# A change to a kernel

A Trainium2 kernel in raw Bass. Each change is traced through the code before it is run; then its result is given, and at the end why.

## The inputs

From the reference program:

~~~python
kernel_name = 'mk_cond_seq_d4_seqx_r4_b946c6'
~~~

The reference program's inputs, by name, type and shape:

~~~text
x: float32 [4, 512, 256]
cond_1024: float32 [4, 256]
L0_cond_norm1_w: float32 [256]
L0_cond_film1_w: float32 [256, 512]
L0_cond_film1_b: float32 [512]
L0_cond_q_w: float32 [256, 256]
L0_cond_q_b: float32 [256]
L0_cond_k_w: float32 [256, 256]
L0_cond_k_b: float32 [256]
L0_cond_v_w: float32 [256, 256]
L0_cond_v_b: float32 [256]
L0_cond_proj_w: float32 [256, 256]
L0_cond_proj_b: float32 [256]
L0_cond_norm2_w: float32 [256]
L0_cond_film2_w: float32 [256, 512]
L0_cond_film2_b: float32 [512]
L0_cond_mlp_w1: float32 [256, 1024]
L0_cond_mlp_b1: float32 [1024]
L0_cond_mlp_w2: float32 [1024, 256]
L0_cond_mlp_b2: float32 [256]
L1_cond_mat_qkv_w: float32 [768, 256]
L1_cond_q_bias: float32 [256]
L1_cond_v_bias: float32 [256]
L1_cond_scale_mul: float32 [1, 16, 1, 1]
L1_cond_proj_w: float32 [256, 256]
L1_cond_proj_b: float32 [256]
L1_cond_ada_w: float32 [1536, 256]
L1_cond_ada_b: float32 [1536]
L1_cond_fc1_w: float32 [1024, 256]
L1_cond_fc1_b: float32 [1024]
L1_cond_fc2_w: float32 [256, 1024]
L1_cond_fc2_b: float32 [256]
L2_cond_Wqkv: float32 [256, 768]
L2_cond_bqkv: float32 [768]
L2_cond_Wproj: float32 [256, 256]
L2_cond_bproj: float32 [256]
L2_cond_W1: float32 [256, 1024]
L2_cond_b1: float32 [1024]
L2_cond_W2: float32 [1024, 256]
L2_cond_b2: float32 [256]
L2_cond_Wt: float32 [256, 1536]
L2_cond_bt: float32 [1536]
L2_cond_g1: float32 [256]
L2_cond_be1: float32 [256]
L2_cond_g2: float32 [256]
L2_cond_be2: float32 [256]
L3_cond_ln_g: float32 [256]
L3_cond_ln_b: float32 [256]
L3_cond_Wg: float32 [256, 256]
L3_cond_bg: float32 [256]
L3_cond_Wb: float32 [256, 256]
L3_cond_bb: float32 [256]
L3_cond_Wqkv: float32 [768, 256]
L3_cond_bqkv: float32 [768]
L3_cond_Wp: float32 [256, 256]
L3_cond_bp: float32 [256]
L3_cond_W1: float32 [1024, 256]
L3_cond_b1: float32 [1024]
L3_cond_W2: float32 [256, 1024]
L3_cond_b2: float32 [256]
~~~

## The kernel

This version passes the check below. Parts that the changes do not touch are left out, as marked.

~~~python
from contextlib import ExitStack
import concourse.bass as bass
from concourse import mybir
F32 = mybir.dt.float32
F32R = mybir.dt.float32r
ALU = mybir.AluOpType
ACT = mybir.ActivationFunctionType
AX_X = mybir.AxisListType.X
LAYERS, BATCH, TOK, DIM, HID = 4, 4, 512, 256, 1024
HEADS, HD = 16, 16
P = 128
CH = DIM // P
TT = TOK // P
MT = HID // P
UNITS = HEADS // 4
JOBS = LAYERS * BATCH
TICKS = UNITS * TT
STAT, NORM = 6, 8
LEAD = 6
RING = 4
SBANKS = 3
PROBS = 8
BLK = 64
KS = 3 * HD
EPS = (1e-6, 1e-6, 1e-5, 1e-5)
SCALE = (DIM ** -0.5, 1.0, HD ** -0.5, 1.0)
C_Q, C_K, C_V, C_B1, C_MB, C_G, C_BE, N_COL = 0, 2, 4, 6, 14, 22, 26, 30
R_PB, R_FB, R_LB, POST_ROWS = 0, DIM, 2 * DIM, 3 * DIM
GATE_ROWS = 2 * DIM
LAYER_ROWS = POST_ROWS + GATE_ROWS
R_QK, R_SM, HEAD_ROWS = 0, 2 * DIM, 2 * DIM + HEADS
def layer(j):
    return j // BATCH
def batch(j):
    return j % BATCH
def multi(j):
    return layer(j) > 0
def prep(j):
    at = {t: [] for t in range(TICKS)}
    if j >= JOBS:
        return at
    at[0] += [("hT1", j, c) for c in range(CH)]
    if layer(j) == 1:
        at[2] += [("qktok", j, 0), ("qktok", j, 1)]
        at[3] += [("qkss", j, 0), ("qktok", j, 2), ("qkss", j, 1)]
        at[4] += [("qktok", j, 3), ("qkss", j, 2)]
        at[5] += [("qkss", j, 3), ("qkroot", j, 0), ("v", j, 0)]
        at[6] += [("qkrs", j, 0), ("qknorm", j, 0), ("qknorm", j, 1), ("v", j, 1)]
        at[6] += [("qknorm", j, 2), ("qknorm", j, 3)]
        at[7] += [(x, j, i) for i in range(2) for x in "qk"] + [("stack", UNITS * j, 0)]
    else:
        at[2] += [("q", j, 0)]
        at[3] += [("k", j, 0)]
        at[4] += [("q", j, 1)]
        at[5] += [("k", j, 1)]
        at[6] += [("v", j, 0), ("stack", UNITS * j, 0)]
        at[7] += [("v", j, 1)]
    at[9] += [("stack", UNITS * j + 1, 0)]
    at[12] += [("stack", UNITS * j + 2, 0)]
    return at
def post(j):
    at = {t: [] for t in range(TICKS)}
    if multi(j):
        at[1] += [("oT1", j, c) for c in range(TT)]
        at[2] += [("oT2", j, c) for c in range(CH)]
        at[3] += [("proj", j, 0)]
        at[4] += [("proj", j, 1)]
        at[5] += [("stat2", j, 0)]
        at[6] += [("norm2", j, 0)]
    if layer(j) < LAYERS - 1:
        at[7] += [("hT2", j, c) for c in range(CH)]
        for m, t in enumerate((8, 8, 9, 9, 10, 10, 11, 11)):
            at[t] += [("fc1", j, m)]
        at[10] += [("gelu", j, 0)]
        at[12] += [("gelu", j, 1)]
        for t in range(TT):
            at[12 + t] += [("fc2", j, t)]
    else:
        for t in range(TT):
            at[7 + t] += [("final", j, t)]
            at[10 + t] += [("store", j, t)]
    return at
def spread(main, rest):
    out, n = [], 0
    for i, step in enumerate(main):
        out.append(step)
        upto = len(rest) * (i + 1) // len(main)
        out += rest[n:upto]
        n = upto
    return out + rest[n:]
def single_window(w):
    j, n = w - 1, w + 1
    hT2, fc1, fc2 = [], [], []
# ... lines 94 to 96 left out
        fc2 = [("fc2", j, t) for t in range(TT)]
# ... lines 98 to 105 left out
    av = [("av0", w, 0), ("av0", w, 1)]
    proj = [("proj", w, 0), ("proj", w, 1)]
# ... lines 108 to 129 left out
    steps[i:i] = [split[1], load[2]]
    steps += [split[2], ("vones", n, 0)] + av + [("qktok", n, 0), ("qktok", n, 1)] + proj
    steps += [("qkss", n, 0), ("qktok", n, 2), ("qkss", n, 1), ("qktok", n, 3), ("qkss", n, 2), ("qkss", n, 3)]
    steps += [("qkroot", n, 0), ("v", n, 0)] + stats + [("qkrs", n, 0), ("v", n, 1)] + fc2[:1]
    steps += [("qknorm", n, t) for t in range(TT)] + norms + [(x, n, i) for i in range(2) for x in "qk"]
    steps += [("stack", u, 0), ("stack", u + 1, 0), ("stack", u + 2, 0)] + fc2[1:]
    steps += [("max", u, i) for i in range(16)]
    steps += [("max", u + 1, i) for i in range(4)] + [("shift", u, 0)] + [("max", u + 1, i) for i in range(4, 8)]
    return steps
def multi_window(w):
    before, after = post(w - 1), prep(w + 1)
    plan, last = [], layer(w) == LAYERS - 1
    for t in range(TICKS):
        g, c = divmod(t, TT)
        rest = after[t] + before[t] if t in (2, 3) else before[t] + after[t]
        if w + 2 < JOBS and t in (STAT, NORM):
            rest.append(("stat1" if t == STAT else "norm1", w + 2, 0))
        if t == 0:
            rest = [("stack", UNITS * w + 3, 0)] + rest
# ... lines 149 to 157 left out
            if batch(w) == 2 and t in (10, 12, 14):
                rest.append(("split_qkv", n, (t - 10) // 2))
        if batch(w) == 1:
            if t == 1:
                rest.append(("split_wp", layer(w), 0))
            if t in (3, 5, 7, 9) and not last:
                rest.append(("split_w1", layer(w), (t - 3) // 2))
        v = t + LEAD
        u = UNITS * w + v // TT
        maxima = [("max", u, 4 * (v % TT) + n) for n in range(4)] if u < UNITS * JOBS else []
        shift = []
        if v % TT == 0 and UNITS * w + v // TT - 1 < UNITS * JOBS:
            if last:
                shift = [("shift", u - 1, 0)]
            else:
                rest = rest[:len(rest) // 2] + [("shift", u - 1, 0)] + rest[len(rest) // 2:]
        s = [("scores", UNITS * w + g, 4 * c + n) for n in range(4)]
        if t > 0:
            av = [("av", UNITS * w + (t - 1) // TT, (t - 1) % TT)]
        else:
            av = [("av", UNITS * w - 1, TT - 1)] if w > BATCH else []
        m = maxima
        if any(step[0] == "gelu" for step in rest):
            n = rest.index(next(step for step in rest if step[0] == "gelu")) + 1
            plan += s[:2] + m[:1] + shift + s[2:] + m[1:2] + rest[:n] + m[2:3] + av + m[3:] + rest[n:]
        else:
            plan += spread(m[:1] + s[:2] + shift + m[1:2] + av + m[2:3] + s[2:] + m[3:], rest)
        if t in (8, 10, 12) and batch(w) == 2 and not last:
            plan.append(("load_qkv", layer(w) + 1, (t - 8) // 2))
        if t == 15 and batch(w) == 0:
            plan.append(("load_wp", layer(w), 0))
            if not last:
                plan.append(("load_w2", layer(w), 0))
        if t in (1, 3, 5, 7) and batch(w) == 1 and not last:
            plan.append(("load_w1", layer(w), t // 2))
        if t == 15 and batch(w) == 1 and not last and mod_rows(layer(w) + 1) > 1:
# ... lines 194 to 199 left out
def mod_rows(l):
    return 2 if l < LAYERS - 1 else 1
def plan_steps():
    plan = [("load_mod", 0, 0)] + [("load_qkv", 0, n) for n in range(3)] + [("load_mod", 0, 1), ("load_wp", 0, 0)]
    plan += [("load_w1", 0, n) for n in range(4)] + [("load_w2", 0, 0), ("stat1", 0, 0), ("norm1", 0, 0)]
    plan += [("modrow", 0, 0), ("mod", 0, 0)] + [("split_qkv", 0, n) for n in range(3)]
    plan += [s for t in range(TICKS) for s in prep(0)[t] if s[0] not in ("stack", "v")]
    plan += [("load_mod", 1, 0), ("stat1", 1, 0), ("norm1", 1, 0)]
    for w in range(BATCH):
        steps = single_window(w)
        if w == 0:
            i = steps.index(("mod", 0, 1))
            steps[i:i] = [("headscale", 1, 0), ("load_gate", 1, 0)]
        if w in (1, 2):
            steps = [("modrow", 1, w - 1)] + steps + [("mod", 1, w - 1), ("load_mod", w, 2 - w)]
        plan += steps
        if w == 2:
            plan.append(("load_qkv", 1, 0))
    for w in range(BATCH, JOBS):
        plan += multi_window(w)
    plan.append(("av", UNITS * JOBS - 1, TT - 1))
    for steps in post(JOBS - 1).values():
        plan += steps
    return plan
PLAN = plan_steps()
RINGED = ("hT1", "v", "qktok", "q", "k", "max", "shift", "oT1", "oT2", "proj", "hT2", "fc1",
          "fc2", "gate", "modrow", "mod", "pT0", "av0")
NTH, USE, USES = {}, {}, []
_count = {}
for _s in PLAN:
    _count[_s[0]] = _count.get(_s[0], 0) + 1
    NTH[_s] = _count[_s[0]]
    if _s[0] in RINGED:
        USE[_s] = len(USES)
        USES.append(_s)
TMP_BEFORE, _last = {}, {}
for _s in PLAN:
    if _s[0] in ("proj", "fc2"):
        _tiles = (2 * _s[2], 2 * _s[2] + 1) if _s[0] == "proj" else (_s[2],)
        TMP_BEFORE[_s] = sorted({_last[t] for t in _tiles if t in _last})
        _last.update({t: _s for t in _tiles})
PIECES = [s for s in PLAN if s[0].startswith("split")]
CUTS = [s for s in PLAN if s[0] in ("hT1", "hT2", "oT2", "av0")]
def nth(kind, a, i=0):
    return NTH[(kind, a, i)]
def use(kind, a, i=0):
    return USE[(kind, a, i)] + 1
def cond_blocks_kernel(nc, x, cond, cols, rows, wqkv, wp, w1, w2, wmod, wgate, out):
    x_v = x.rearrange("b (t p) d -> p b t d", p=P)
    out_v = out.rearrange("b (t p) d -> p b t d", p=P)
    with ExitStack() as ctx:
        def sb(name, shape, dt=F32):
            return ctx.enter_context(nc.sbuf_tensor(name, shape, dt))
        def sem(name):
            return ctx.enter_context(nc.semaphore(name))
        X = sb("X", [P, BATCH * TT, DIM])
# ... lines 256 to 289 left out
        qh = sb("qh", [P, 2, TOK], F32R)
        ql = sb("ql", [P, 2, TOK], F32R)
        kh = sb("kh", [P, 2, TOK], F32R)
        kl = sb("kl", [P, 2, TOK], F32R)
        SQ = [sb(f"SQ{i}", [P, 2, TOK], F32R) for i in range(4)]
        SK = [sb(f"SK{i}", [P, 2, TOK], F32R) for i in range(4)]
        VW = HEADS * (HD + 1)
        V = [sb(f"V{i}", [P, TT, VW + 16]) for i in range(2)]
        probs = sb("probs", [P, PROBS, TOK])
# ... lines 299 to 306 left out
        rstd = sb("rstd", [P, 2, TT])
        mhalf = sb("mhalf", [P, TT])
        ss = sb("ss", [P, TT, 2 * HEADS])
        rs = sb("rs", [P, TT, 2 * HEADS])
        rcp = sb("rcp", [P, 2, HEADS])
        nm0 = sb("nm0", [P, TT])
        nb0 = sb("nb0", [P, TT])
        sum0 = sb("sum0", [P, TT])
        rc0 = sb("rc0", [P, TT])
        ST = [ctx.enter_context(nc.psum_tensor(f"ST{i}", [P, TOK], F32)) for i in range(SBANKS)]
        AVB = ctx.enter_context(nc.psum_tensor("AVB", [P, TOK], F32))
        ring = [ctx.enter_context(nc.psum_tensor(f"ring{i}", [P, TOK], F32)) for i in range(RING)]
        def bank(kind, a, i=0):
            return ring[USE[(kind, a, i)] % RING]
        kinds = sorted({s[0] for s in PLAN if not s[0].startswith("load") and s[0] not in ("stack", "store")})
        done = {k: sem("done_" + k) for k in kinds}
        pe_ring = sem("pe_ring")
        pe_scores = sem("pe_scores")
        pe_av = sem("pe_av")
        pe_s0 = sem("pe_s0")
        unit_out = sem("unit_out")
        hi_ready = sem("hi_ready")
        sq_ready = sem("sq_ready")
        hi_in = {k: sem("hi_" + k) for k in ("hT1", "hT2", "oT2", "av0")}
        w_hi = sem("w_hi")
        rstd1, rstd2 = sem("rstd1"), sem("rstd2")
        ss_ready = sem("ss_ready")
        nb_ready = sem("nb_ready")
        exp0 = sem("exp0")
        y1, y2 = sem("y1"), sem("y2")
# ... lines 337 to 349 left out
        gates_ready = sem("gates_ready")
        final_dve = sem("final_dve")
        first_in = [sem(f"first_in{n}") for n in range(sum(s[1] == 0 for s in PIECES))]
        def STACK_IN(u):
            return 16 * 12 * ((u - UNITS * BATCH) // 4 + 1)
        def SHIFT_IN(u):
            return 16 * 2 * ((u - UNITS * BATCH) // 2 + 1)
        def slot_free(eng, u):
            if u - 4 >= UNITS * BATCH:
                eng.wait_ge(pe_scores, nth("scores", u - 4, 4 * TT - 1))
        def unit_job(u):
            return u // UNITS
        def wcond(l):
            return condS if l in (1, 2) else condT
        parts_of = {"split_qkv": (wqkv_h, wqkv_l), "split_wp": (wp_h, wp_l), "split_w1": (w1_h, w1_l)}
        def piece(kind, a, i):
            if a == 0:
                return gT[:, PIECES.index((kind, a, i)), :].rearrange("p (c n) -> p c n", c=CH)
            return raw[:, :, :]
        def whole(act, kind, a, i):
            n = CUTS.index((kind, a, i))
            if n >= 2:
                act.wait_ge(done[CUTS[n - 2][0]], nth(*CUTS[n - 2]))
            return full[:, n % 2, :]
        block = ctx.enter_context(nc.Block())
        @block.sync
        def _(sp):
# ... lines 377 to 379 left out
            for kind, a, i in PLAN:
                if kind in ("load_qkv", "load_wp", "load_w1"):
# ... lines 382 to 386 left out
                    got = raw_in if a > 0 else first_in[n]
                    sp.dma_start(piece(*step), src.rearrange("(c p) n -> p c n", p=P)).then_inc(got, 16)
                    if kind == "load_wp":
                        if a > 0:
                            sp.wait_ge(y2, nth("fc2", a * BATCH - 1, TT - 1))
                        r = a * LAYER_ROWS
                        sp.dma_start(rowp[:, :], rows[r:r + POST_ROWS].partition_broadcast(P)).then_inc(in_rowp, 16)
# ... lines 394 to 399 left out
                elif kind == "load_w2":
                    if a > 0:
                        sp.wait_ge(pe_ring, use("fc2", a * BATCH - 1, TT - 1))
                    sp.dma_start(w2_s[:, :, :], w2[a].rearrange("(m p) n -> p m n", p=P)).then_inc(in_w2, 16)
                elif kind == "load_mod":
                    if a > 0 and i == 0:
                        sp.wait_ge(pe_ring, use("modrow", a - 1, mod_rows(a - 1) - 1 if a > 1 else 0))
                    elif a > 0:
                        sp.wait_ge(pe_ring, use("modrow", a, 0))
                    dst = wgate_s if (a, i) == (0, 1) else wmod_s
                    src = wmod[a, :, 2 * DIM * i:2 * DIM * (i + 1)]
                    sp.dma_start(dst[:, :, :], src.rearrange("(c p) n -> p c n", p=P)).then_inc(in_mod[i], 16)
                elif kind == "load_gate":
                    if a > 1:
                        sp.wait_ge(pe_ring, use("gate", a * BATCH - 1))
                        sp.wait_ge(done["gate"], nth("gate", a * BATCH - 1))
                    else:
                        sp.wait_ge(pe_ring, use("modrow", 0, 1))
                    sp.dma_start(wgate_s[:, :, :], wgate[a - 1].rearrange("(c p) n -> p c n", p=P)).then_inc(in_gate, 16)
                    r = a * LAYER_ROWS + POST_ROWS
# ... lines 420 to 432 left out
                elif kind == "shift":
                    sp.wait_ge(done["shift"], nth("shift", a))
                    for par in range(2):
                        d = SQ[a % 4][BLK * par + KS:BLK * par + KS + 1, :, :]
# ... lines 437 to 447 left out
                        sp.wait_ge(done["final"], nth("final", a, 0) + i // 2)
                    sp.dma_start(out_v[:, batch(a), i], tok2[:, i, :]).then_inc(out_sem, 16)
            sp.wait_ge(out_sem, 16 * BATCH * TT)
        @block.tensor
        def _(pe):
            def claim(kind, a, i):
                n = USE[(kind, a, i)]
                if n >= RING:
                    k, b, m = USES[n - RING]
                    pe.wait_ge({"proj": y1, "fc2": y2}.get(k, hi_in.get(k, done[k])), nth(k, b, m))
                return ring[n % RING]
            def product(out, stationary, moving, first, last):
                (sh, sl), (mh, ml) = stationary, moving
                pe.matmul(out, sh, mh, start=first, stop=False)
                pe.matmul(out, sh, ml, start=False, stop=False)
                return pe.matmul(out, sl, mh, start=False, stop=last)
            pe.wait_ge(const_ready, 1)
            for kind, a, i in PLAN:
                o = claim(kind, a, i) if kind in RINGED else None
# ... lines 467 to 478 left out
                elif kind == "mod":
                    pe.wait_ge(done["modrow"], nth("modrow", a, i))
                    for m in range(4):
                        mm = pe.transpose(o[:, BATCH * m:BATCH * (m + 1)], mrow[:, m * P:(m + 1) * P],
# ... lines 483 to 507 left out
                    if layer(a) == 1:
                        pe.wait_ge(done["qknorm"], nth("qknorm", a, TT - 1))
                        for t in range(TT):
                            mm = pe.transpose(o[:, t * P:(t + 1) * P], qk[:, t, off:off + P], ident[:, :])
                    else:
                        for c in range(CH):
                            mm = product(o[:, :], [w[:, c, off:off + P] for w in (wqkv_h, wqkv_l)],
                                         [h[:, c, :] for h in (hT_h, hT_l)], c == 0, c == CH - 1)
                elif kind == "max":
                    if i == 0:
                        pe.wait_ge(stacked[a % 4], STACK_IN(a))
                    n, c = i % 4, i // 4
                    r = BLK * (n % 2)
                    mm = pe.matmul(o[:, :], SQ[a % 4][r:r + KS, n // 2, c * P:(c + 1) * P],
                                   SK[a % 4][r:r + KS, n // 2, :], start=True, stop=True)
                elif kind == "shift":
                    pe.wait_ge(done["max"], nth("max", a, 15))
                    mm = pe.transpose(o[0:16, 0:P], m16[:, a % 2, :], ident[:, :])
                elif kind == "scores":
                    t, c, n = nth("scores", a, i) - 1, i // 4, i % 4
                    if i == 0:
                        pe.wait_ge(shifted[a % 2], SHIFT_IN(a))
                    if t >= SBANKS:
                        pe.wait_ge(done["scores"], t + 1 - SBANKS)
                    else:
                        pe.wait_ge(exp0, BATCH * TT)
                    r = BLK * (n % 2)
                    mm = pe.matmul(ST[t % SBANKS][:, :], SK[a % 4][r:r + KS + 1, n // 2, c * P:(c + 1) * P],
                                   SQ[a % 4][r:r + KS + 1, n // 2, :], start=True, stop=True)
                    mm.then_inc(pe_scores, 1)
                    continue
                elif kind == "av":
                    j, g = divmod(a, UNITS)
                    t = nth("av", a, i) - 1
                    if i == 0:
                        pe.wait_ge(done["v"], nth("v", j, 1))
                        if t > 0:
                            pe.wait_ge(unit_out, t // TT)
                    for n in range(4):
                        pe.wait_ge(done["scores"], 4 * t + n + 1)
                        h = 4 * g + n
                        mm = pe.matmul(AVB[32 * n:32 * n + 32, :], V[j % 2][:, i, (HD + 1) * h:(HD + 1) * h + 32],
                                       probs[:, (4 * t + n) % PROBS, :],
                                       start=(i == 0), stop=(i == TT - 1))
                    mm.then_inc(pe_av, 1)
                    continue
                elif kind == "scores0":
                    t = nth("scores0", a, i) - 1
                    if i == 0:
                        pe.wait_ge(done["q"], nth("q", a, 1))
                        pe.wait_ge(done["k"], nth("k", a, 1))
                    if t >= SBANKS:
                        pe.wait_ge(exp0, t + 1 - SBANKS)
                    for c in range(CH):
                        mm = product(ST[t % SBANKS][:, :], [x[:, c, i * P:(i + 1) * P] for x in (qh, ql)],
                                     [x[:, c, :] for x in (kh, kl)], c == 0, c == CH - 1)
                    mm.then_inc(pe_s0, 1)
                    continue
                elif kind == "pT0":
                    pe.wait_ge(done["soft0"], nth("soft0", a, i))
                    for t in range(TT):
                        mm = pe.transpose(o[:, t * P:(t + 1) * P], probs[:, i, t * P:(t + 1) * P], ident[:, :])
                elif kind == "av0":
                    pe.wait_ge(done["pT0"], nth("pT0", a, TT - 1))
                    pe.wait_ge(done["v"], nth("v", a, 1))
                    for t in range(TT):
                        mm = pe.matmul(o[:, :], V[a % 2][:, t, i * P:(i + 1) * P], oU[:, t, :],
# ... lines 575 to 583 left out
                elif kind == "proj":
                    if multi(a):
                        pe.wait_ge(done["oT2"], nth("oT2", a, CH - 1))
                    else:
                        pe.wait_ge(done["av0"], nth("av0", a, 1))
                    pe.wait_ge(done["split_wp"], nth("split_wp", layer(a)))
                    for t in range(2):
# ... lines 591 to 601 left out
                elif kind == "fc2":
                    pe.wait_ge(in_w2, 16 * (layer(a) + 1))
                    for m in range(MT):
                        if m % (MT // 2) == 0:
                            pe.wait_ge(done["gelu"], nth("gelu", a, m // (MT // 2)))
                        mm = pe.matmul(o[:, 0:DIM], gT[:, m, i * P:(i + 1) * P], w2_s[:, m, :],
                                       start=(m == 0), stop=(m == MT - 1))
                if mm is not None:
                    mm.then_inc(pe_ring, 1)
        @block.scalar
        def _(act):
            act.wait_ge(cond_in, 16)
            act.activation(condE[:, :, :], condT[:, :, :], ACT.Exp, scale=-1.0).then_inc(e_ready, 1)
            act.wait_ge(cols_in, 16)
            for kind, a, i in PLAN:
                if kind.startswith("split"):
                    hi = parts_of[kind][0]
                    n = PIECES.index((kind, a, i))
                    got = first_in[n] if a == 0 else raw_in
                    act.wait_ge(got, 16 if a == 0 else 16 * (n + 1 - len(first_in)))
                    if a > 0:
                        last = {"split_qkv": ("v", a * BATCH - 1, 1), "split_wp": ("proj", a * BATCH - 1, 1),
                                "split_w1": ("fc1", a * BATCH - 1, MT - 1)}[kind]
                        act.wait_ge(pe_ring, use(*last))
                    act.activation(hi[:, :, DIM * i:DIM * (i + 1)], piece(kind, a, i), ACT.Copy).then_inc(w_hi, 1)
                elif kind == "headscale":
                    act.wait_ge(clip_ready, 1)
                    act.activation(smrow[:, :], smrow[:, :], ACT.Exp).then_inc(done[kind], 1)
                elif kind == "modrow":
                    act.wait_ge(pe_ring, use(kind, a, i))
                    if i > 0 or a > 0:
                        act.wait_ge(pe_ring, use("mod", a, 0) if i > 0 else use("mod", a - 1, mod_rows(a - 1) - 1))
                    act.activation(mrow[:, :], bank(kind, a, i)[0:BATCH, :], ACT.Copy
                                   ).then_inc(done[kind], 1)
                elif kind in ("hT1", "hT2"):
                    l, b, second = layer(a), batch(a), kind == "hT2"
                    act.wait_ge(pe_ring, use(kind, a, i))
                    act.wait_ge(done["mod"], nth("mod", l, min(int(second), mod_rows(l) - 1)))
                    n = 2 * second + i
                    if not second and a > 0 and i == 0:
                        act.wait_ge(pe_ring, use("v", a - 1, 1))
                    if second and i == 0:
                        act.wait_ge(pe_ring, use("proj", a, 1))
                        if a > 0:
                            act.wait_ge(pe_ring, use("fc1", a - 1, MT - 1))
                    hi = postT_h if second else hT_h
                    for dst in (whole(act, kind, a, i), hi[:, i, :]):
                        ins = act.activation(dst, bank(kind, a, i)[:, :], ACT.Identity,
                                             bias=modb[:, l % 2, n, b:b + 1], scale=mods[:, l % 2, n, b:b + 1])
                    ins.then_inc(hi_in[kind], 1)
                elif kind == "v":
                    act.wait_ge(pe_ring, use(kind, a, i))
                    if i == 0 and a >= 2:
                        if multi(a - 2):
                            act.wait_ge(pe_av, nth("av", UNITS * (a - 1) - 1, TT - 1))
                        else:
                            act.wait_ge(pe_ring, use("av0", a - 2, 1))
                    src = bank(kind, a, i)
                    if multi(a):
# ... lines 661 to 678 left out
                    act.activation(rs[:, :, :], ss[:, :, :], ACT.Sqrt).then_inc(done[kind], 1)
                elif kind in ("q", "k"):
                    l = layer(a)
                    act.wait_ge(pe_ring, use(kind, a, i))
                    col = (C_Q if kind == "q" else C_K) + i
                    if a > BATCH:
                        for g in range(UNITS):
                            act.wait_ge(stacked[g], STACK_IN(UNITS * (a - 1) + g))
                    elif a > 0:
                        act.wait_ge(pe_s0, nth("scores0", a - 1, TT - 1))
                    hi = qh if kind == "q" else kh
                    if l == 1:
                        act.activation(hi[:, i, :], bank(kind, a, i)[:, :], ACT.Copy).then_inc(hi_ready, 1)
                    else:
                        act.activation(hi[:, i, :], bank(kind, a, i)[:, :], ACT.Identity,
                                       bias=colv[:, l, col:col + 1]).then_inc(hi_ready, 1)
                elif kind == "scores":
                    n = nth("scores", a, i) - 1
                    act.wait_ge(pe_scores, n + 1)
                    if n >= PROBS:
                        act.wait_ge(pe_av, (n - PROBS) // 4 + 1)
                    elif n == 0:
                        act.wait_ge(pe_ring, use("pT0", BATCH - 1, TT - 1))
                    act.activation(probs[:, n % PROBS, :], ST[n % SBANKS][:, :], ACT.Exp,
                                   scale=SCALE[layer(unit_job(a))]).then_inc(done["scores"], 1)
                elif kind == "scores0":
                    t = nth("scores0", a, i) - 1
                    act.wait_ge(nb_ready, t + 1)
                    if t >= TT:
                        act.wait_ge(pe_ring, use("pT0", a - 1, i))
                        act.wait_ge(done["soft0"], nth("soft0", a - 1, i))
                    act.activation(probs[:, i, :], ST[t % SBANKS][:, :], ACT.Exp, bias=nb0[:, i:i + 1],
                                   scale=SCALE[0], accum_out=sum0[:, i:i + 1]).then_inc(exp0, 1)
                elif kind == "pT0":
                    act.wait_ge(pe_ring, use(kind, a, i))
                    if a > 0:
                        act.wait_ge(pe_ring, use("av0", a - 1, 1))
                    act.activation(oU[:, :, i * P:(i + 1) * P],
                                   bank(kind, a, i)[:, :].rearrange("p (k q) -> p k q", k=TT),
                                   ACT.Copy).then_inc(done[kind], 1)
                elif kind == "av0":
# ... lines 720 to 722 left out
                    for dst in (whole(act, kind, a, i), postT_h[:, i, :]):
                        ins = act.activation(dst, bank(kind, a, i)[:, :], ACT.Identity,
                                             bias=colv[:, 0, C_V + i:C_V + i + 1])
                    ins.then_inc(hi_in[kind], 1)
                elif kind == "av" and i == TT - 1:
                    act.wait_ge(pe_av, nth("av", a, i))
                    j, g = divmod(a, UNITS)
                    if g == 0 and j > BATCH:
                        act.wait_ge(pe_ring, use("oT1", j - 1, TT - 1))
                    if g == 0 and j == BATCH:
                        act.wait_ge(pe_ring, use("av0", j - 1, 1))
                    act.activation(oU[:, g, :], AVB[:, :], ACT.Copy).then_inc(unit_out, 1)
                elif kind == "oT2":
# ... lines 736 to 739 left out
                    elif i == 0:
                        act.wait_ge(pe_ring, use("proj", a - 1, 1))
                    for dst in (whole(act, kind, a, i), postT_h[:, i, :]):
                        ins = act.activation(dst, bank(kind, a, i)[:, :], ACT.Identity,
                                             bias=colv[:, l, C_V + i:C_V + i + 1],
                                             scale=(1.0 if l < LAYERS - 1 else DIM ** -0.5))
                    ins.then_inc(hi_in[kind], 1)
                elif kind == "gelu":
                    half = gT[:, i * MT // 2:(i + 1) * MT // 2, :]
# ... lines 749 to 751 left out
        def _(dve):
            n_seq = [0]
            def link(ins):
                n_seq[0] += 1
                ins.then_inc(dve_seq, 1)
                dve.wait_ge(dve_seq, n_seq[0])
# ... lines 758 to 765 left out
            for kind, a, i in PLAN:
# ... lines 767 to 772 left out
                elif kind == "mod":
# ... lines 774 to 777 left out
                    if nth(kind, a, i) > 1:
                        dve.wait_ge(done["mod"], nth(kind, a, i) - 1)
                    mb = colv[:, l, C_MB + 4 * i:C_MB + 4 * i + 4].unsqueeze(2).to_broadcast([P, 4, BATCH])
                    link(nc.vector.tensor_tensor(modr[:, :, :], bank(kind, a, i)[:, 0:4 * BATCH].rearrange(
# ... lines 782 to 788 left out
                    link(nc.vector.tensor_tensor(sc, sc, be, ALU.mult))
                    nc.vector.tensor_tensor(modb[:, q, n:n + 2, :], sc, sh, ALU.add).then_inc(done["mod"], 1)
                elif kind == "fc1":
                    dve.wait_ge(pe_ring, use(kind, a, i))
                    if i == 0:
                        if a > 0:
                            dve.wait_ge(pe_ring, use("fc2", a - 1, TT - 1))
                        else:
                            dve.wait_ge(done["split_w1"], nth("split_w1", 0, 3))
                    col = C_B1 + i
                    nc.vector.tensor_scalar(gT[:, i, :], bank(kind, a, i)[:, :], colv[:, layer(a), col:col + 1],
                                            None, ALU.add).then_inc(done[kind], 1)
                elif kind in ("hT1", "hT2", "oT2", "av0"):
                    dve.wait_ge(hi_in[kind], nth(kind, a, i))
                    lo, hi = [x[:, i, :] for x in ((hT_l, hT_h) if kind == "hT1" else (postT_l, postT_h))]
                    nc.vector.tensor_tensor(lo, full[:, CUTS.index((kind, a, i)) % 2, :], hi.bitcast(F32),
                                            ALU.subtract).then_inc(done[kind], 1)
                elif kind == "vones":
                    dve.wait_ge(pe_ring, use("av0", a - 2, 1))
                    nc.vector.memset(V[a % 2][:, :, :], 1.0).then_inc(done[kind], 1)
                elif kind == "gate":
# ... lines 810 to 816 left out
                    nc.vector.tensor_tensor(gates[:, a % 2, :], bank(kind, a)[:, :],
                                            rowg[:, :], ALU.add
                                            ).then_inc(done["gate"], 1)
                elif kind in ("stat1", "stat2"):
                    w = int(kind == "stat2")
                    l, b = layer(a), batch(a)
                    if w:
                        dve.wait_ge(done["proj"], nth("proj", a, 1))
                    elif l == 0:
                        dve.wait_ge(x_in[b], 16)
                    else:
                        dve.wait_ge(done["fc2"], nth("fc2", a - BATCH, TT - 1))
                    for t in range(TT):
                        ins = nc.vector.bn_stats(stats[:, w, t, :], X[:, TT * b + t, :])
# ... lines 831 to 875 left out
                elif kind == "qkss":
# ... lines 877 to 880 left out
                    nc.vector.tensor_reduce(ss[:, i, :], sq[:, :].rearrange("p (h d) -> p h d", d=HD),
                                            AX_X, ALU.add).then_inc(done[kind], 1)
                elif kind == "qkroot":
                    dve.wait_ge(done["qkss"], nth("qkss", a, TT - 1))
                    nc.vector.tensor_scalar(ss[:, :, :], ss[:, :, :], 1e-24, None, ALU.max).then_inc(ss_ready, 1)
                elif kind == "qkrs":
                    dve.wait_ge(done["qkroot"], nth("qkroot", a))
# ... lines 888 to 904 left out
                                                ALU.subtract).then_inc(done[kind], 1)
                    else:
                        nc.vector.scalar_tensor_tensor(out=lo[:, i, :], in0=bank(kind, a, i)[:, :],
                                                       scalar=colv[:, l, col:col + 1], in1=hi[:, i, :].bitcast(F32),
                                                       op0=ALU.add, op1=ALU.subtract).then_inc(done[kind], 1)
                elif kind == "max":
                    n, c = i % 4, i // 4
                    col = ((n % 2) * 2 + n // 2) * TT + c
                    dve.wait_ge(pe_ring, use(kind, a, i))
                    if i == 0 and a - 2 >= UNITS * BATCH:
                        dve.wait_ge(pe_ring, use("shift", a - 2))
                    nc.vector.tensor_reduce(m16[:, a % 2, col:col + 1], bank(kind, a, i)[:, :], AX_X, ALU.max,
                                            negate=True).then_inc(done["max"], 1)
                elif kind == "shift":
                    dve.wait_ge(pe_ring, use(kind, a))
                    if a - 2 >= UNITS * BATCH:
                        dve.wait_ge(shifted[a % 2], SHIFT_IN(a - 2))
                    r = 32 * (a % 2)
                    nc.vector.tensor_copy(cT[r:r + 16, :], bank(kind, a)[0:16, 0:P]).then_inc(done["shift"], 1)
                elif kind == "scores0":
                    t = nth(kind, a, i) - 1
                    dve.wait_ge(pe_s0, t + 1)
                    if t >= TT:
                        dve.wait_ge(exp0, t + 1 - TT)
                    link(nc.vector.tensor_reduce(nm0[:, i:i + 1], ST[t % SBANKS][:, :], AX_X, ALU.max, negate=True))
                    nc.vector.tensor_scalar(nb0[:, i:i + 1], nm0[:, i:i + 1], SCALE[0], None, ALU.mult
                                            ).then_inc(nb_ready, 1)
                elif kind == "soft0":
                    dve.wait_ge(exp0, nth(kind, a, i))
                    link(nc.vector.reciprocal(rc0[:, i:i + 1], sum0[:, i:i + 1]))
                    nc.vector.tensor_scalar(probs[:, i, :], probs[:, i, :], rc0[:, i:i + 1], None,
                                            ALU.mult).then_inc(done["soft0"], 1)
                elif kind == "oT1":
                    dve.wait_ge(pe_ring, use(kind, a, i))
# ... lines 939 to 947 left out
                elif kind in ("proj", "fc2"):
                    l = layer(a)
                    dve.wait_ge(pe_ring, use(kind, a, i))
                    for step in TMP_BEFORE[(kind, a, i)]:
                        dve.wait_ge(done[step[0]], nth(*step))
                    off = R_PB if kind == "proj" else R_FB
                    dve.wait_ge(in_rowp, 16 * (l + 1))
                    if kind == "proj":
                        nc.vector.tensor_tensor(tmp[:, 2 * i:2 * i + 2, :],
                                                bank(kind, a, i)[:, :].rearrange("p (t d) -> p t d", t=2),
                                                rowp[:, off:off + DIM].unsqueeze(1).to_broadcast([P, 2, DIM]), ALU.add
                                                ).then_inc(y1, 1)
                    else:
                        nc.vector.tensor_tensor(tmp[:, i, :], bank(kind, a, i)[:, 0:DIM], rowp[:, off:off + DIM],
                                                ALU.add).then_inc(y2, 1)
        @block.gpsimd
        def _(pool):
            n_seq = [0]
            def link(ins):
                n_seq[0] += 1
                ins.then_inc(pool_seq, 1)
                pool.wait_ge(pool_seq, n_seq[0])
# ... lines 970 to 973 left out
            for kind, a, i in PLAN:
                if kind.startswith("split"):
                    hi, lo = [w[:, :, DIM * i:DIM * (i + 1)] for w in parts_of[kind]]
                    pool.wait_ge(w_hi, PIECES.index((kind, a, i)) + 1)
                    nc.gpsimd.tensor_tensor(lo, piece(kind, a, i), hi.bitcast(F32), ALU.subtract
                                            ).then_inc(done[kind], 1)
# ... lines 980 to 996 left out
                elif kind in ("proj", "fc2"):
                    l, b = layer(a), batch(a)
                    n, t = (2, 2 * i) if kind == "proj" else (1, i)
                    pool.wait_ge(y1 if kind == "proj" else y2, nth(kind, a, i))
                    y = tmp[:, t:t + n, :]
                    if l in (1, 2):
                        pool.wait_ge(done["gate"], nth("gate", a))
                        off = 0 if kind == "proj" else DIM
                        g = gates[:, a % 2, off:off + DIM].unsqueeze(1).to_broadcast([P, n, DIM])
# ... lines 1006 to 1012 left out
                elif kind == "gate" and layer(a) == LAYERS - 1:
                    pool.wait_ge(done["gate"], nth("gate", a))
                    gm, bt = gates[:, a % 2, 0:DIM], gates[:, a % 2, DIM:2 * DIM]
                    if batch(a) > 0:
# ... lines 1017 to 1033 left out
def kernel(**inputs):
# ... lines 1035 to 1039 left out
    def regroup(w):
        return w.reshape(HEADS, HD, 3, -1).transpose(2, 0, 1, 3).reshape(3 * DIM, -1)
    def parts(w, order):
        return np.concatenate([w[..., DIM * n:DIM * (n + 1)] for n in order], axis=-1)
    def by_unit(w, blocks):
        out = [w[..., DIM * n:DIM * (n + 1)] for n in range(w.shape[-1] // DIM)]
        for n in range(blocks):
            v = out[n].reshape(-1, UNITS, 2, 2, HD).transpose(0, 2, 1, 3, 4)
            out[n] = v.reshape(w.shape[:-1] + (DIM,))
        return np.concatenate(out, axis=-1)
# ... lines 1050 to 1086 left out
    for name, a in host.items():
        a = np.ascontiguousarray(a)
        arrays[f"in_{name}"] = a
        args.append(nc.dram_tensor(f"in_{name}", a.shape, mybir.dt.from_np(a.dtype), kind="ExternalInput").ap())
    out = nc.dram_tensor("out", (BATCH, TOK, DIM), F32, kind="ExternalOutput").ap()
# ... lines 1092 to 1095 left out
~~~

## The check

Each version is built for the chip and then run in the instruction-level simulator with its race detector on. The run must end, and the outputs must be finite and agree with the reference within bounds. A version can fail by a data race, a semaphore race, a deadlock, NaN or inf, wrong values, a read of memory that it has not written, or a refusal by the build. The simulator fills memory that was never written with NaN and refuses most reads of bytes that still belong to an earlier tile.

## Change 1, to the kernel above

~~~diff
--- before.py
+++ after.py
@@ -17,8 +17,7 @@
 TICKS = UNITS * TT
 STAT, NORM = 6, 8
 LEAD = 6
-RING = 4
-SBANKS = 3
+RING = 7
 PROBS = 8
 BLK = 64
 KS = 3 * HD
@@ -136,6 +135,10 @@
     steps += [("max", u, i) for i in range(16)]
     steps += [("max", u + 1, i) for i in range(4)] + [("shift", u, 0)] + [("max", u + 1, i) for i in range(4, 8)]
     return steps
+def row_pairs(scores, maxima):
+    if not maxima:
+        return scores
+    return [s for n in (0, 2) for s in (scores[n], maxima[n + 1], scores[n + 1], maxima[n])]
 def multi_window(w):
     before, after = post(w - 1), prep(w + 1)
     plan, last = [], layer(w) == LAYERS - 1
@@ -164,24 +167,15 @@
                 rest.append(("split_w1", layer(w), (t - 3) // 2))
         v = t + LEAD
         u = UNITS * w + v // TT
-        maxima = [("max", u, 4 * (v % TT) + n) for n in range(4)] if u < UNITS * JOBS else []
-        shift = []
-        if v % TT == 0 and UNITS * w + v // TT - 1 < UNITS * JOBS:
-            if last:
-                shift = [("shift", u - 1, 0)]
-            else:
-                rest = rest[:len(rest) // 2] + [("shift", u - 1, 0)] + rest[len(rest) // 2:]
-        s = [("scores", UNITS * w + g, 4 * c + n) for n in range(4)]
+        plan += row_pairs([("scores", UNITS * w + g, 4 * c + n) for n in range(4)],
+                          [("max", u, 4 * (v % TT) + n) for n in range(4)] if u < UNITS * JOBS else [])
         if t > 0:
-            av = [("av", UNITS * w + (t - 1) // TT, (t - 1) % TT)]
-        else:
-            av = [("av", UNITS * w - 1, TT - 1)] if w > BATCH else []
-        m = maxima
-        if any(step[0] == "gelu" for step in rest):
-            n = rest.index(next(step for step in rest if step[0] == "gelu")) + 1
-            plan += s[:2] + m[:1] + shift + s[2:] + m[1:2] + rest[:n] + m[2:3] + av + m[3:] + rest[n:]
-        else:
-            plan += spread(m[:1] + s[:2] + shift + m[1:2] + av + m[2:3] + s[2:] + m[3:], rest)
+            plan.append(("av", UNITS * w + (t - 1) // TT, (t - 1) % TT))
+        elif w > BATCH:
+            plan.append(("av", UNITS * w - 1, TT - 1))
+        if v % TT == 0 and u - 1 < UNITS * JOBS:
+            plan.append(("shift", u - 1, 0))
+        plan += [s for s in rest if s[0] == "gelu"] + [s for s in rest if s[0] != "gelu"]
         if t in (8, 10, 12) and batch(w) == 2 and not last:
             plan.append(("load_qkv", layer(w) + 1, (t - 8) // 2))
         if t == 15 and batch(w) == 0:
@@ -223,7 +217,7 @@
     return plan
 PLAN = plan_steps()
 RINGED = ("hT1", "v", "qktok", "q", "k", "max", "shift", "oT1", "oT2", "proj", "hT2", "fc1",
-          "fc2", "gate", "modrow", "mod", "pT0", "av0")
+          "fc2", "gate", "modrow", "mod", "pT0", "av0", "scores", "scores0")
 NTH, USE, USES = {}, {}, []
 _count = {}
 for _s in PLAN:
@@ -313,7 +307,6 @@
         nb0 = sb("nb0", [P, TT])
         sum0 = sb("sum0", [P, TT])
         rc0 = sb("rc0", [P, TT])
-        ST = [ctx.enter_context(nc.psum_tensor(f"ST{i}", [P, TOK], F32)) for i in range(SBANKS)]
         AVB = ctx.enter_context(nc.psum_tensor("AVB", [P, TOK], F32))
         ring = [ctx.enter_context(nc.psum_tensor(f"ring{i}", [P, TOK], F32)) for i in range(RING)]
         def bank(kind, a, i=0):
@@ -321,9 +314,7 @@
         kinds = sorted({s[0] for s in PLAN if not s[0].startswith("load") and s[0] not in ("stack", "store")})
         done = {k: sem("done_" + k) for k in kinds}
         pe_ring = sem("pe_ring")
-        pe_scores = sem("pe_scores")
         pe_av = sem("pe_av")
-        pe_s0 = sem("pe_s0")
         unit_out = sem("unit_out")
         hi_ready = sem("hi_ready")
         sq_ready = sem("sq_ready")
@@ -356,7 +347,7 @@
             return 16 * 2 * ((u - UNITS * BATCH) // 2 + 1)
         def slot_free(eng, u):
             if u - 4 >= UNITS * BATCH:
-                eng.wait_ge(pe_scores, nth("scores", u - 4, 4 * TT - 1))
+                eng.wait_ge(pe_ring, use("scores", u - 4, 4 * TT - 1))
         def unit_job(u):
             return u // UNITS
         def wcond(l):
@@ -454,7 +445,8 @@
                 n = USE[(kind, a, i)]
                 if n >= RING:
                     k, b, m = USES[n - RING]
-                    pe.wait_ge({"proj": y1, "fc2": y2}.get(k, hi_in.get(k, done[k])), nth(k, b, m))
+                    freed = {"proj": y1, "fc2": y2, "scores0": exp0}.get(k, hi_in.get(k))
+                    pe.wait_ge(done[k] if freed is None else freed, nth(k, b, m))
                 return ring[n % RING]
             def product(out, stationary, moving, first, last):
                 (sh, sl), (mh, ml) = stationary, moving
@@ -514,28 +506,22 @@
                             mm = product(o[:, :], [w[:, c, off:off + P] for w in (wqkv_h, wqkv_l)],
                                          [h[:, c, :] for h in (hT_h, hT_l)], c == 0, c == CH - 1)
                 elif kind == "max":
-                    if i == 0:
+                    if i < 2:
                         pe.wait_ge(stacked[a % 4], STACK_IN(a))
                     n, c = i % 4, i // 4
                     r = BLK * (n % 2)
                     mm = pe.matmul(o[:, :], SQ[a % 4][r:r + KS, n // 2, c * P:(c + 1) * P],
                                    SK[a % 4][r:r + KS, n // 2, :], start=True, stop=True)
                 elif kind == "shift":
-                    pe.wait_ge(done["max"], nth("max", a, 15))
+                    pe.wait_ge(done["max"], max(nth("max", a, 14), nth("max", a, 15)))
                     mm = pe.transpose(o[0:16, 0:P], m16[:, a % 2, :], ident[:, :])
                 elif kind == "scores":
-                    t, c, n = nth("scores", a, i) - 1, i // 4, i % 4
+                    c, n = i // 4, i % 4
                     if i == 0:
                         pe.wait_ge(shifted[a % 2], SHIFT_IN(a))
-                    if t >= SBANKS:
-                        pe.wait_ge(done["scores"], t + 1 - SBANKS)
-                    else:
-                        pe.wait_ge(exp0, BATCH * TT)
                     r = BLK * (n % 2)
-                    mm = pe.matmul(ST[t % SBANKS][:, :], SK[a % 4][r:r + KS + 1, n // 2, c * P:(c + 1) * P],
+                    mm = pe.matmul(o[:, :], SK[a % 4][r:r + KS + 1, n // 2, c * P:(c + 1) * P],
                                    SQ[a % 4][r:r + KS + 1, n // 2, :], start=True, stop=True)
-                    mm.then_inc(pe_scores, 1)
-                    continue
                 elif kind == "av":
                     j, g = divmod(a, UNITS)
                     t = nth("av", a, i) - 1
@@ -552,17 +538,12 @@
                     mm.then_inc(pe_av, 1)
                     continue
                 elif kind == "scores0":
-                    t = nth("scores0", a, i) - 1
                     if i == 0:
                         pe.wait_ge(done["q"], nth("q", a, 1))
                         pe.wait_ge(done["k"], nth("k", a, 1))
-                    if t >= SBANKS:
-                        pe.wait_ge(exp0, t + 1 - SBANKS)
                     for c in range(CH):
-                        mm = product(ST[t % SBANKS][:, :], [x[:, c, i * P:(i + 1) * P] for x in (qh, ql)],
+                        mm = product(o[:, :], [x[:, c, i * P:(i + 1) * P] for x in (qh, ql)],
                                      [x[:, c, :] for x in (kh, kl)], c == 0, c == CH - 1)
-                    mm.then_inc(pe_s0, 1)
-                    continue
                 elif kind == "pT0":
                     pe.wait_ge(done["soft0"], nth("soft0", a, i))
                     for t in range(TT):
@@ -685,7 +666,7 @@
                         for g in range(UNITS):
                             act.wait_ge(stacked[g], STACK_IN(UNITS * (a - 1) + g))
                     elif a > 0:
-                        act.wait_ge(pe_s0, nth("scores0", a - 1, TT - 1))
+                        act.wait_ge(pe_ring, use("scores0", a - 1, TT - 1))
                     hi = qh if kind == "q" else kh
                     if l == 1:
                         act.activation(hi[:, i, :], bank(kind, a, i)[:, :], ACT.Copy).then_inc(hi_ready, 1)
@@ -694,12 +675,12 @@
                                        bias=colv[:, l, col:col + 1]).then_inc(hi_ready, 1)
                 elif kind == "scores":
                     n = nth("scores", a, i) - 1
-                    act.wait_ge(pe_scores, n + 1)
+                    act.wait_ge(pe_ring, use(kind, a, i))
                     if n >= PROBS:
                         act.wait_ge(pe_av, (n - PROBS) // 4 + 1)
                     elif n == 0:
                         act.wait_ge(pe_ring, use("pT0", BATCH - 1, TT - 1))
-                    act.activation(probs[:, n % PROBS, :], ST[n % SBANKS][:, :], ACT.Exp,
+                    act.activation(probs[:, n % PROBS, :], bank(kind, a, i)[:, :], ACT.Exp,
                                    scale=SCALE[layer(unit_job(a))]).then_inc(done["scores"], 1)
                 elif kind == "scores0":
                     t = nth("scores0", a, i) - 1
@@ -707,7 +688,7 @@
                     if t >= TT:
                         act.wait_ge(pe_ring, use("pT0", a - 1, i))
                         act.wait_ge(done["soft0"], nth("soft0", a - 1, i))
-                    act.activation(probs[:, i, :], ST[t % SBANKS][:, :], ACT.Exp, bias=nb0[:, i:i + 1],
+                    act.activation(probs[:, i, :], bank(kind, a, i)[:, :], ACT.Exp, bias=nb0[:, i:i + 1],
                                    scale=SCALE[0], accum_out=sum0[:, i:i + 1]).then_inc(exp0, 1)
                 elif kind == "pT0":
                     act.wait_ge(pe_ring, use(kind, a, i))
@@ -911,7 +892,7 @@
                     n, c = i % 4, i // 4
                     col = ((n % 2) * 2 + n // 2) * TT + c
                     dve.wait_ge(pe_ring, use(kind, a, i))
-                    if i == 0 and a - 2 >= UNITS * BATCH:
+                    if i < 2 and a - 2 >= UNITS * BATCH:
                         dve.wait_ge(pe_ring, use("shift", a - 2))
                     nc.vector.tensor_reduce(m16[:, a % 2, col:col + 1], bank(kind, a, i)[:, :], AX_X, ALU.max,
                                             negate=True).then_inc(done["max"], 1)
@@ -923,10 +904,10 @@
                     nc.vector.tensor_copy(cT[r:r + 16, :], bank(kind, a)[0:16, 0:P]).then_inc(done["shift"], 1)
                 elif kind == "scores0":
                     t = nth(kind, a, i) - 1
-                    dve.wait_ge(pe_s0, t + 1)
+                    dve.wait_ge(pe_ring, use(kind, a, i))
                     if t >= TT:
                         dve.wait_ge(exp0, t + 1 - TT)
-                    link(nc.vector.tensor_reduce(nm0[:, i:i + 1], ST[t % SBANKS][:, :], AX_X, ALU.max, negate=True))
+                    link(nc.vector.tensor_reduce(nm0[:, i:i + 1], bank(kind, a, i)[:, :], AX_X, ALU.max, negate=True))
                     nc.vector.tensor_scalar(nb0[:, i:i + 1], nm0[:, i:i + 1], SCALE[0], None, ALU.mult
                                             ).then_inc(nb_ready, 1)
                 elif kind == "soft0":
~~~

### Trace

1. The diff in order.
 - Constants: `RING` goes from 4 to 7 and `SBANKS` goes.
 - New `row_pairs` interleaves scores and maxima.
 - `multi_window`: each tick is now pairs, `av`, `shift`, gelu, then the rest; `spread` is no longer used there.
 - `RINGED` gains `scores` and `scores0`.
 - The `ST` banks and the semaphores `pe_scores` and `pe_s0` go.
 - `slot_free` waits on `pe_ring`.
 - `claim` gains `"scores0": exp0`.
 - PE: `max` waits for `i < 2`, `shift` waits on the larger of two counts, `scores`/`scores0` write `o` and fall through to the common increment.
 - ACT and DVE: `q`/`k`, `scores` and `scores0` wait on `pe_ring` and read `bank(...)`; DVE `max` guards `i < 2`.

2. Space. The old PSUM is 3 `ST` + 1 `AVB` + 4 ring = 8 tensors of 512 fp32, which is 2 KiB each. The new one is 7 + 1 = 8. PSUM has 8 banks per partition, so it fits exactly. Two semaphores fewer are allocated. SBUF is unchanged.

3. Counting of `pe_ring`. `use` is `USE + 1`, so every ringed step must increment exactly once. Both `scores` and `scores0` lose their own increment and their `continue`, and set `mm`, so they reach `if mm is not None: mm.then_inc(pe_ring, 1)`. `av` keeps its `continue` and is not ringed. The Trainium skill's TensorE page states that matmuls start and complete in program order, so count N means that the first N ringed steps are done.

4. Release of a bank. `scores` use n goes to `ring[n % 7]` and waits for step n-7.
 - If that step is a `scores`, `freed` is None and the wait is `done["scores"]` at its `nth`, incremented by the Exp that read the bank.
 - If it is `scores0`, there are two readers: DVE `tensor_reduce`, then ACT Exp. Is `exp0` late enough? ACT first does `act.wait_ge(nb_ready, t + 1)`, and `nb_ready` is raised by the DVE instruction after `link(tensor_reduce)`. So `exp0` at t+1 implies that both reads ended.
 - `max` and `shift` release through `done[k]`, counted on DVE in PLAN order, which is what `NTH` counts.
 - `hT1`, `hT2`, `oT2` and `av0` use `hi_in`, on the last of two ACT reads; `proj`/`fc2` use `y1`/`y2`. Each is the counter of a reader of the bank.

 The `done` increments for `qktok`, `v`, `oT1` and the `q`/`k` subtraction are partly left out.

5. Order of the maxima. `row_pairs` gives s0, max1, s1, max0, s2, max3, s3, max2. So in a multi tick index 1 comes before 0, and 15 before 14. Which lines assumed otherwise?
 - PE `stacked` wait: both i=0 and i=1 wait, so whichever comes first is covered.
 - DVE guard on `m16` against `shift` of a-2: likewise `i < 2`.
 - PE `shift`: `max(nth("max", a, 14), nth("max", a, 15))`. In order 13, 12, 15, 14 the last is 14; in the single window it is 15. Both are covered, so all 16 columns of `m16[:, a % 2, :]` are written before the transpose.

 Scores still run 0, 1, 2, 3, so the `i == 0` wait on `shifted` is on the first and `slot_free` with index 15 is on the last.

6. Do the maxima join across windows? The single window that precedes window 4 gives unit 16 all sixteen, unit 17 indices 0 to 7, and `shift` 16. Window 4, t=0: v=6, u=17, indices 8..11; t=1: 12..15; t=2: v=8, u=18, indices 0..3, and `shift` of 17. Scores of 17 begin at t=4. Middle, window 8, t=10: v=16, u=36, `shift` 35, scores of 35 at t=12. Last window 15: t=9 has v=15, u=63, indices 12..15; t=10 has u=64, which is not below 64, so `maxima` is empty, and `shift` 63 is issued since u-1 = 63. At t=14, u-1 = 64 is refused. Every unit gets one shift.

7. Stacks before maxima. A max placed ahead of its stack in PLAN could stop PE for ever. Stack 4w+3 is at t=0, its first max at t=6. Stack 4w+4 is at t=6 or 7, needed at t=10. Stack 4w+5 is at t=9, needed at t=14. Stack 4w+6 is at t=12, needed at t=2 of the next window. `slot_free` for 4w+5 needs scores 4w+1, which end at t=7; for 4w+6, scores 4w+2, which end at t=11. All point backwards.

8. Deadlock through the one ring. PE at use n now needs the reader of n-7, where scores formerly had their own banks. PE, ACT, DVE, Pool and SP walk PLAN in order, so a cycle needs a wait on a later step, or waits that run in a circle inside one step.
 - ACT `scores` n waits `pe_av` at (n-8)//4+1: scores 8..11 need one `av`. Tick t issues scores t, then av t-1, so av t-2 is already behind.
 - `av` waits `done["scores"]` up to 4t+4, the scores one tick back.
 - ACT `scores0` waits on `pT0` and `soft0` of job a-1.
 - `shift` at the end of tick 2 precedes scores of that unit at tick 4; SP `load_w2` at t=15 waits for `fc2` of job w-1, placed at t=12..15 before it.
 - gelu now leads its rest: gelu 0 at t=10 follows fc1 0..3 of t=8 and 9, gelu 1 at t=12 follows fc1 4..7 of t=8..11. The wait inside gelu is left out; by its half of `gT` nothing later is needed. fc2 0 at t=12 comes after gelu 1.

 Printed waits all go to earlier or same steps, and inside a step they run in no circle; induction over PLAN then gives progress. Single-window ordering is partly left out.

9. Waits that went with removed lines. The `exp0` wait at BATCH*TT on PE protected only `ST`; the claims cover banks now. `probs` reuse by scores is guarded by ACT's `pe_ring` wait on `pT0` of the last job at n == 0, and slots 4..7 are not used in layer 0. The PE wait on `done["scores"]` at t-2 is gone, but `av` waits for its own probs. `q`/`k` overwriting `qh`/`kh` waits for `use("scores0", a - 1, TT - 1)`, the last reader.

10. Row tiles. s0 reads partitions 0..48 and max1 reads 64..111, so they may overlap in the array. The Trainium skill's PSUM page forbids two row tiles writing one bank at once. Consecutive uses n and n+1 are distinct modulo 7, and a bank comes back only after a reader that itself waited for the earlier matmul. Separate banks, so no collision.

11. Semaphore uniqueness. `shifted[a % 2]` is raised for a+2 only after PE's shift transpose of a+2, which follows scores (a,0) on PE: for a = 4w+1, tick 10 against tick 4. `stacked[a % 4]` for a+4 follows scores (a,15), hence PE's waits on a. `pe_ring` has PE as sole incrementer, `exp0` has ACT, `done["max"]` has DVE.

12. Weighing. No printed line gives a fault. The riskiest access is the ring bank of a `scores0` step with two readers; `act.wait_ge(nb_ready, t + 1)` ahead of `exp0` closes it, with the swapped maxima next, closed by `i < 2` and the `max(nth...)`. What remains is a forward wait or an old name in unprinted lines. The forecast is a pass.

Verdict before the run: it passes the check (chance of passing: 86 in 100).

### Result

The version passed the check. It also gave the right result on a Trainium2 chip.

## Why change 1 passed

A near version failed with a data race:

~~~text
RaceCondition: Single-core race (core 0)
READ(SK2) without proper synchronization with prior op WRITE(SK2) that updates stacked2 to 128, but this READ only waited on stacked2 >= 0. The prior op is SDMA packets on HWDGE queue of SP (qSPDynamicHW) engines 0,1,2,3,4,5,6,7,8,9,10,11,12,13,14,15 (#58 on engine 0).
Prior Instruction I-126 :  SP DMACopy out=[dt.float32@SK2_set+65536:[[1024, 16], [1, 1024]]] in=[dt.float32@kh_set+81920:[[1024, 16], [1, 1024]]] queue=qSPDynamicHW mode=Copy oob_is_err=True cce_op=AluOpType.bypass single_packet=False ant_dge_precooked=False  update:S[stacked2]+=16
[cut]
~~~

From that version to this one:

~~~diff
--- before.py
+++ after.py
@@ -507,5 +507,5 @@
                                          [h[:, c, :] for h in (hT_h, hT_l)], c == 0, c == CH - 1)
                 elif kind == "max":
-                    if i == 0:
+                    if i < 2:
                         pe.wait_ge(stacked[a % 4], STACK_IN(a))
                     n, c = i % 4, i // 4
@@ -514,5 +514,5 @@
                                    SK[a % 4][r:r + KS, n // 2, :], start=True, stop=True)
                 elif kind == "shift":
-                    pe.wait_ge(done["max"], nth("max", a, 15))
+                    pe.wait_ge(done["max"], max(nth("max", a, 14), nth("max", a, 15)))
                     mm = pe.transpose(o[0:16, 0:P], m16[:, a % 2, :], ident[:, :])
                 elif kind == "scores":
@@ -893,5 +893,5 @@
                     col = ((n % 2) * 2 + n // 2) * TT + c
                     dve.wait_ge(pe_ring, use(kind, a, i))
-                    if i == 0 and a - 2 >= UNITS * BATCH:
+                    if i < 2 and a - 2 >= UNITS * BATCH:
                         dve.wait_ge(pe_ring, use("shift", a - 2))
                     nc.vector.tensor_reduce(m16[:, a % 2, col:col + 1], bank(kind, a, i)[:, :], AX_X, ALU.max,
~~~

The riskiest point is that `row_pairs` puts `maxima[1]` before `maxima[0]`, while some waits sat on one index. The rule comes from the code and the message: PE must wait on `stacked[a % 4]` before its first read of that unit's stacks.

In the kernel before the change, maxima ran 0, 1, 2, 3, so `if i == 0:` met the first. In a multi tick the order is now 1, 0, 3, 2, so `if i < 2:` puts the wait on whichever of the two comes first.

The near version had `if i == 0:`. The message names a READ of `SK2` that "only waited on stacked2 >= 0" while SP writes of `kh` rows into it were outstanding. `SK[2]` first serves unit 18. Its maxima begin in window 4 at t=2 with index 1, which did not wait on `stacked[2]`, while `STACK_IN(18)` is 192. The reader is likely that index 1 matmul; the message names only the writer.

The other two hunks guard the same swap: `shift` must follow index 14, now last, and DVE must not overwrite `m16` before the shift of unit a-2. No run shows either failing alone.

The merged ring holds because `claim` waits for the reader of the step 7 uses back; for `scores0`, `exp0` follows both reads through `nb_ready`.

The trace in hindsight. The forecast was right. Step 5 decided it: it found the swapped order and closed all three guards that the near version lacked.

One detail of step 8 is false: "gelu 1 at t=12 follows fc1 4..7 of t=8..11". By the tuple in `post`, fc1 4..7 stand at t=10 and t=11; the conclusion is unchanged. The same step's "`shift` at the end of tick 2" is also inexact: the diff appends `shift` after `av` and ahead of gelu and the rest of the tick, which is still before the scores of tick 4.

Steps 4, 6, 7, 8 and 11 leaned in part on left-out lines: some `done` increments, the single-window order, the gelu waits and the stack lines. The pass settles for the checker that no deadlock or race hid there, and the chip run gave the right result.

To carry over. When a change reorders the steps of a group, look for every wait placed on the group's first index and every count taken at its last index, on each engine, and check that they still meet the step that is now first or last.
